# A change to a kernel

A Trainium2 kernel in raw Bass for eight cores. Each change is traced through the code before it is run; then its result is given, and at the end why.

## The inputs

From the reference program:

~~~python
kernel_name = 'mk_seq_postln_d1_jaxref_2048_bf9530'
def setup_inputs(seed: int = 0):
    np.random.seed(seed)
    _w = jnp.asarray
    def _L0_attn_setup():
        import jax, jax.numpy as jnp
        import numpy as np
        D_MODEL = 2048
        N_HEADS = 32
        N_KV_HEADS = 8
        HEAD_DIM = D_MODEL // N_HEADS
        ROPE_THETA = 10000.0
        def _build_rope_cache(seq_len, head_dim, theta):
            half = head_dim // 2
            inv_freq = 1.0 / theta ** (jnp.arange(half, dtype=jnp.float32) / half)
            pos = jnp.arange(seq_len, dtype=jnp.float32)
            freqs = jnp.outer(pos, inv_freq)
            return (jnp.cos(freqs), jnp.sin(freqs))
        def _apply_rope(x, cos, sin):
            x_even = x[..., ::2]
            x_odd = x[..., 1::2]
            c = cos[None, None]
            s = sin[None, None]
            rot_even = x_even * c - x_odd * s
            rot_odd = x_even * s + x_odd * c
            return jnp.stack((rot_even, rot_odd), axis=-1).reshape(x.shape)
        key = jax.random.key(seed)
        k0, k1, k2, k3, k4 = jax.random.split(key, 5)
        B, S = (2, 2048)
        scale = 0.02
        x = jax.random.normal(k0, (B, S, D_MODEL), dtype=jnp.float32)
        Wq = jax.random.normal(k1, (D_MODEL, N_HEADS * HEAD_DIM), dtype=jnp.float32) * scale
        Wk = jax.random.normal(k2, (D_MODEL, N_KV_HEADS * HEAD_DIM), dtype=jnp.float32) * scale
        Wv = jax.random.normal(k3, (D_MODEL, N_KV_HEADS * HEAD_DIM), dtype=jnp.float32) * scale
        Wo = jax.random.normal(k4, (D_MODEL, D_MODEL), dtype=jnp.float32) * scale
        return {'x': x, 'Wq': Wq, 'Wk': Wk, 'Wv': Wv, 'Wo': Wo}
    _L0_attn_in = _L0_attn_setup()
    def _L0_ffn_setup():
        import jax, jax.numpy as jnp
        import numpy as np
        DIM = 2048
        HID = 5632
        ZERO_POINT = 128.0
        def _qlinear(x, wq, scale):
            W = (wq.astype(jnp.float32) - ZERO_POINT) * scale[:, None]
            return jnp.einsum('bsd,hd->bsh', x, W)
        key = jax.random.key(seed)
        ks = jax.random.split(key, 7)
        B, S = (4, 2048)
        sg = jax.random.uniform(ks[1], (HID,)) * (0.02 / np.sqrt(DIM)) + 0.0001
        su = jax.random.uniform(ks[3], (HID,)) * (0.02 / np.sqrt(DIM)) + 0.0001
        sd = jax.random.uniform(ks[5], (DIM,)) * (0.02 / np.sqrt(HID)) + 0.0001
        return {'x': jax.random.normal(ks[0], (B, S, DIM), dtype=jnp.float32), 'wq_gate': jax.random.randint(ks[2], (HID, DIM), 0, 256, dtype=jnp.int32), 's_gate': sg, 'wq_up': jax.random.randint(ks[4], (HID, DIM), 0, 256, dtype=jnp.int32), 's_up': su, 'wq_down': jax.random.randint(ks[6], (DIM, HID), 0, 256, dtype=jnp.int32), 's_down': sd}
    _L0_ffn_in = _L0_ffn_setup()
    _d = {
        "L0_attn_x": _L0_attn_in["x"],
        "L0_attn_Wq": _L0_attn_in["Wq"],
        "L0_attn_Wk": _L0_attn_in["Wk"],
        "L0_attn_Wv": _L0_attn_in["Wv"],
        "L0_attn_Wo": _L0_attn_in["Wo"],
        "L0_ffn_wq_gate": _L0_ffn_in["wq_gate"],
        "L0_ffn_s_gate": _L0_ffn_in["s_gate"],
        "L0_ffn_wq_up": _L0_ffn_in["wq_up"],
        "L0_ffn_s_up": _L0_ffn_in["s_up"],
        "L0_ffn_wq_down": _L0_ffn_in["wq_down"],
        "L0_ffn_s_down": _L0_ffn_in["s_down"],
    }
    _x0 = _d["L0_attn_x"]
    _d["L0_attn_x"] = jax.random.normal(jax.random.fold_in(jax.random.key(seed), 1), (4, 2048, 2048), dtype=_x0.dtype)
    del _x0
    return _d
~~~

## The kernel

This version passes the check below. Parts that the changes do not touch are left out, as marked.

~~~python
import os
import numpy as np
import ml_dtypes
from contextlib import ExitStack
import concourse.bass as bass
import concourse.mybir as mybir
from concourse.bass_utils import run_bass_kernel_spmd
F32 = mybir.dt.float32
BF16 = mybir.dt.bfloat16
I32 = mybir.dt.int32
AF = mybir.ActivationFunctionType
ALU = mybir.AluOpType
B, S, D = 4, 2048, 2048
NHQ, NKV, HD = 32, 8, 64
HID = 5632
THETA = 10000.0
EPS = 1e-5
ND = D // 128
NH = HID // 128
NO = 1024
NT = 8
GRP = 11
NG = NH // GRP
EXPB = -24.0
KB = 1024
_EVEN = [h for h in range(NHQ) if (h // 4) % 2 == 0]
_ODD = [h for h in range(NHQ) if (h // 4) % 2 == 1]
SLOT_HEADS = []
# ... lines 29 to 31 left out
NP = NHQ // 2
UNITS = []
for _b, _us in ((0, [[(0, 0)], [(1, 0)], [(2, 1), (6, 3)], [(3, 1), (7, 3)], [(4, 2), (5, 2)]]),
                (1, [[(_k, 0)] for _k in range(10)] + [[(10, 1), (14, 3)], [(11, 1), (15, 3)],
                                                       [(12, 2), (13, 2)]])):
    for _us1 in _us:
        _segs, _o = [], 0
        for _kc, _lo in _us1:
            _segs.append((_kc, _lo, _o, 512 - 128 * _lo))
            _o += 512 - 128 * _lo
        UNITS.append((_b, _segs, _us1[0][0] // 2 >= 4 * _b))
NU = len(UNITS)
BLOCK = [range(0, 5), range(5, 18)]
MASKED = [u for u in range(NU) if UNITS[u][2]]
NM = len(MASKED)
R = 8
PV_AT = {0: (1, (13, 14)), 1: (1, (15, 16, 17)), 2: (0, (15, 16, 17)), 6: (0, (0, 1)), 7: (1, (0, 1, 2)),
         8: (0, (2, 3, 4)), 9: (1, (3, 4)), 11: (1, (5,)), 13: (0, (5, 6, 7, 8)), 14: (1, (6, 7, 8)),
         15: (1, (9, 10, 11, 12)), 16: (0, (9, 10, 11, 12, 13, 14))}
Q_AT = {0: (0, 3), 1: (3, 4), 2: (4, 5), 3: (5, 8), 4: (8, 12), 5: (12, 16), 6: (16, 19), 8: (19, 20),
        9: (20, 22), 10: (22, 25), 11: (25, 29), 12: (29, 32)}
Q_FIRST = (8, 11)
WO_AT = {4: (0, 4), 5: (4, 8), 6: (8, 11), 8: (11, 12), 9: (12, 14), 10: (14, 17), 11: (17, 21), 12: (21, 24),
         13: (24, 25), 14: (25, 26), 17: (26, 30)}
def _pv_order():
    order = []
    for p in range(NP + 1):
        for u in sorted(PV_AT):
            turn, units = PV_AT[u]
            pp = p - 1 if units[0] > u else p
            if 0 <= pp < NP:
                order += [(pp, w, turn) for w in units]
    return order
PV_ORDER = _pv_order()
PV_POS = {k: i for i, k in enumerate(PV_ORDER)}
PV_UNIT = {(p, u): 1 + max(PV_POS[p, u, k] for k in range(2)) for p in range(NP) for u in range(NU)}
PV_BLOCK = {(p, b): max(PV_UNIT[p, u] for u in BLOCK[b]) for p in range(NP) for b in range(2)}
PV_FIRST = {(p, b): min(PV_POS[p, u, k] for u in BLOCK[b] for k in range(2)) for p in range(NP) for b in range(2)}
SEQ = [(0, 0), (1, 0), (0, 1), (1, 1)] + [(c, th) for c in range(2, NH) for th in range(2)]
DONE = [max(q for q, s in enumerate(SEQ) if s[0] == c) + 1 for c in range(NH)]
WBANK = [6, 7, 0, 1, 2, 3, 4, 5]
def _own_positions(half):
    return np.concatenate([np.arange((2 * s + half) * 128, (2 * s + half + 1) * 128) for s in range(NT)])
def build_program():
    nc = bass.Bass("TRN2", target_bir_lowering=False)
    x_d = nc.dram_tensor("x", [4, 128, ND * 512], F32, kind="ExternalInput").ap()
    xt_d = nc.dram_tensor("xt", [NT, 128, D], F32, kind="ExternalInput").ap()
    wq_d = nc.dram_tensor("wq", [16, 128, 2048], F32, kind="ExternalInput").ap()
    wk_d = nc.dram_tensor("wk", [8, 128, 1024], F32, kind="ExternalInput").ap()
    wv_d = nc.dram_tensor("wv", [8, 128, 1024], F32, kind="ExternalInput").ap()
    wo_d = nc.dram_tensor("wo", [4, 128, ND * 512], F32, kind="ExternalInput").ap()
    wg_d = nc.dram_tensor("wg", [NH, 128, 2048], I32, kind="ExternalInput").ap()
    wu_d = nc.dram_tensor("wu", [NH, 128, 2048], I32, kind="ExternalInput").ap()
    wd_d = nc.dram_tensor("wd", [NH, 128, 2048], I32, kind="ExternalInput").ap()
    sg_d = nc.dram_tensor("sg", [128, NH], F32, kind="ExternalInput").ap()
    su_d = nc.dram_tensor("su", [128, NH], F32, kind="ExternalInput").ap()
    sd_d = nc.dram_tensor("sd", [128, D], F32, kind="ExternalInput").ap()
    id_d = nc.dram_tensor("ident", [128, 128], F32, kind="ExternalInput").ap()
    ck_d = nc.dram_tensor("ck", [128, S], F32, kind="ExternalInput").ap()
    sk_d = nc.dram_tensor("sk", [128, S], F32, kind="ExternalInput").ap()
    msk_d = nc.dram_tensor("msk", [128, 256], F32, kind="ExternalInput").ap()
    out_d = nc.dram_tensor("out", [NT, 128, D], F32, kind="ExternalOutput").ap()
    st = ExitStack()
    with st:
        arena = st.enter_context(nc.sbuf_tensor("arena", [128, 206 * KB], mybir.dt.uint8))
        base0 = 16512
        def at(name, off, cols, dt):
            return nc.alloc_sbuf_tensor_at(name, [128, cols], dt, offset=base0 + off)
        def sem(name):
            return st.enter_context(nc.semaphore(name))
# ... lines 102 to 112 left out
        A_ = 6 * KB
        Xf = at("Xf", A_, ND * S, BF16)
        X32 = at("X32", A_, NT * D, F32)
        T_ = A_ + 64 * KB
        Ck = at("Ck", T_, S, F32)
        Sk = at("Sk", T_ + 8 * KB, S, F32)
        K_ = T_ + 16 * KB
        kT = at("kT", K_, 4 * S, BF16)
        SdB = at("SdB", K_ + 8 * KB, D, F32)
        O_ = K_ + 16 * KB
        Wk = at("Wk", O_, ND * 512, BF16)
        Wv = at("Wv", O_ + 16 * KB, ND * 512, BF16)
        AoT = at("AoT", O_, 16 * NO, BF16)
        V_ = O_ + 32 * KB
        Vst = at("Vst", V_, 16 * 768, BF16)
        Xn = [at(f"Xn{i}", V_ + 16 * KB + i * 4 * KB, D, BF16) for i in range(2)]
        At = [at(f"At{i}", V_ + i * 2 * KB, NO, BF16) for i in range(GRP)]
        E_ = V_ + 24 * KB
        ExpT = at("ExpT", E_, R * 1024, BF16)
        Tmp = [at(f"Tmp{i}", E_ + 12 * KB + i * 2 * KB, 512, F32) for i in range(2)]
        L_ = E_ + 16 * KB
        Wq = [at(f"Wq{i}", L_ + (i + 1) * 4 * KB, 2048, BF16) for i in range(3)]
        qT = [at(f"qT{i}", L_ + 16 * KB + i * 2 * KB, NO, BF16) for i in range(2)]
        Sh = [at(f"Sh{i}", L_ + 20 * KB + i * 2 * KB, 512, F32) for i in range(2)]
        T1 = [at(f"T1{i}", L_ + 24 * KB + i * 2 * KB, 512, F32) for i in range(2)]
        Pc = [at(f"Pc{i}", L_ + i * 2 * KB, 512, F32) for i in range(2)]
        Tr = at("Tr", L_ + 28 * KB, 512, F32)
        RB = at("RB", L_ + 30 * KB, 512, F32)
        Xb = at("Xb", L_, ND * NO, BF16)
        Woa = [at(f"Woa{i}", o, 12 * 512, BF16) for i, o in enumerate((L_ + 4 * KB, K_, V_, E_))]
        Wob = [at(f"Wob{i}", o, 4 * 512, BF16)
               for i, o in enumerate((L_ + 24 * KB, K_ + 12 * KB, V_ + 12 * KB, E_ + 12 * KB))]
        Wg = [at(f"Wg{i}", o, 2048, BF16) for i, o in enumerate((T_, T_ + 8 * KB, K_))]
# ... lines 146 to 148 left out
        with ExitStack() as ps:
            Bk = [ps.enter_context(nc.psum_tensor(f"Bk{i}", [128, 512], F32)) for i in range(8)]
        with ExitStack() as ps:
            Ps = [ps.enter_context(nc.psum_tensor(f"Ps{i}", [128, 1024], F32)) for i in range(2)]
            Po = [ps.enter_context(nc.psum_tensor(f"Po{i}", [128, 512], F32)) for i in range(2)]
            Pq = [ps.enter_context(nc.psum_tensor(f"Pq{i}", [128, 512], F32)) for i in range(2)]
        with ExitStack() as ps:
            Pt = [ps.enter_context(nc.psum_tensor(f"Pt{i}", [128, 1024], BF16)) for i in range(8)]
        s_scal, s_const, s_sd = (sem(n) for n in ("scal", "const", "sd"))
# ... lines 158 to 162 left out
        s_wq = [sem(f"wq{i}") for i in range(3)]
        s_xt = [sem(f"xt{i}") for i in range(4)]
        s_wo = [sem(f"wo{i}") for i in range(4)]
        s_wob = [sem(f"wob{i}") for i in range(4)]
        s_wg = [sem(f"wg{i}") for i in range(3)]
        s_wu = [sem(f"wu{i}") for i in range(3)]
        s_wd = [sem(f"wd{i}") for i in range(GRP)]
        s_one, s_k, s_v, s_q, s_vcp, s_sh, s_t1, s_ss, s_rd = (
            sem(n) for n in ("one", "k", "v", "q", "vcp", "sh", "t1", "ss", "rd"))
        s_s, s_e, s_m, s_pv, s_qh, s_wh, s_po, s_nt, s_norm = (
            sem(n) for n in ("s", "e", "m", "pv", "qh", "wh", "po", "nt", "norm"))
        s_y, s_res, s_bn, s_ag, s_sq, s_rs, s_nb, s_xn, s_tp, s_xbv, s_xba, s_xf = (
            sem(n) for n in ("y", "res", "bn", "ag", "sq", "rs", "nb", "xn", "tp", "xbv", "xba", "xf"))
        s_dg, s_du, s_dd, s_g, s_u, s_silu, s_a, s_dn, s_tm, s_ev, s_o, s_oh, s_out = (
            sem(n) for n in ("dg", "du", "dd", "g", "u", "silu", "a", "dn", "tm", "ev", "o", "oh", "outs"))
        Xf3 = Xf[:].rearrange("p (d t) -> p d t", t=S)
        def pe_k(t, nb, j, dcs):
            for dc in dcs:
                mm = t.matmul(Bk[j][:], Wk[:, dc * 512 + j * 128: dc * 512 + (j + 1) * 128],
                              Xf[:, dc * S + nb * 512: dc * S + (nb + 1) * 512],
                              start=(dc == 0), stop=(dc == 15))
            return mm
        def pe_v(t, nb, tt, bank, dcs):
            for dc in dcs:
                mm = t.matmul(Bk[bank][:],
                              Xf[:, dc * S + nb * 512 + tt * 128: dc * S + nb * 512 + (tt + 1) * 128],
                              Wv[:, dc * 512:(dc + 1) * 512], start=(dc == 0), stop=(dc == 15))
            return mm
        def pe_q(t, p, b, out, dcs):
            for dc in dcs:
                rhs = Xf[:, dc * S + b * 1024: dc * S + (b + 1) * 1024].rearrange(
                    "p (s c) -> p s c", c=256)[:, :, 0:128]
                mm = t.matmul(out.rearrange("p (s c) -> p s c", c=128),
                              Wq[p % 3][:, dc * 128:(dc + 1) * 128], rhs,
                              start=(dc == 0), stop=(dc == 15))
            return mm
        def pe_kv(t):
            for pc in range(8):
# ... lines 201 to 208 left out
                for tt in range(4):
                    mm = pe_v(t, 0, tt, 4 + tt, dcs)
                    if pc == 7:
                        mm.then_inc(s_v, 1)
            for nb in (1, 2):
                for pc in range(4):
                    t.wait_ge(s_x[4 * (nb - 1) + pc], 16)
                    for tt in range(4):
                        if pc == 0:
                            t.wait_ge(s_vcp, 4 * (nb - 1) + tt + 1)
                        mm = pe_v(t, nb, tt, 4 + tt, range(4 * pc, 4 * pc + 4))
                        if pc == 3:
                            mm.then_inc(s_v, 1)
                for j in range(4):
                    t.wait_ge(s_t1, 4 * (nb - 1) + j + 1)
                    pe_k(t, nb, j, range(16)).then_inc(s_k, 1)
            for pc in range(4):
                t.wait_ge(s_x[8 + pc], 16)
            for j in range(4):
                t.wait_ge(s_t1, 8 + j + 1)
                pe_k(t, 3, j, range(16)).then_inc(s_k, 1)
            t.wait_ge(s_wq[0], 16)
            for b in range(2):
                t.wait_ge(s_vcp, 8 + b + 1)
                pe_q(t, 0, b, Bk[4 + b][:], range(16)).then_inc(s_q, 1)
            for tt in range(4):
                if tt < 2:
                    t.wait_ge(s_vcp, 8 + 2 + tt + 1)
                else:
                    t.wait_ge(s_t1, 16 + tt - 2 + 1)
                pe_v(t, 3, tt, (6, 7, 4, 5)[tt], range(16)).then_inc(s_v, 1)
        def act_kv(a):
            a.wait_ge(s_one, 1)
            for kc in range(16):
                bank = 4 + kc % 4 if kc < 12 else (6, 7, 4, 5)[kc - 12]
                a.wait_ge(s_v, kc + 1)
                src = Bk[bank][:].rearrange("p (g e c) -> p g e c", e=2, c=64)
                dst = Vst[:, kc * 768:(kc + 1) * 768].rearrange("p (g e c) -> p g e c", e=3, c=64)
                a.copy(dst[:, :, 0:3:2, :], src).then_inc(s_vcp, 1)
        def dve_rope_in(v, r, src, cos, w):
            if r >= 2:
                v.wait_ge(s_rd, r - 1)
            v.stream_shuffle(Sh[r % 2][:], src, [i ^ 1 for i in range(32)]).then_inc(s_sh, 1)
            v.tensor_tensor(T1[r % 2][:].rearrange("p (s c) -> p s c", c=w),
                            src.rearrange("p (s c) -> p s c", c=w), cos, ALU.mult).then_inc(s_t1, 1)
        def dve_rope_sin(v, r, sin, w):
            sh = Sh[r % 2][:].rearrange("p (s c) -> p s c", c=w)
            v.wait_ge(s_sh, r + 1)
            v.tensor_tensor(sh, sh, sin, ALU.mult).then_inc(s_ss, 1)
        def rope_add(eng, r, dst):
            eng.wait_ge(s_t1, r + 1)
            eng.wait_ge(s_ss, r + 1)
            eng.tensor_tensor(dst, T1[r % 2][:], Sh[r % 2][:], ALU.add).then_inc(s_rd, 1)
        def dve_q_in(v, p, b, src):
            v.wait_ge(s_q, 2 * p + b + 1)
            cos = Ck[:, b * 1024:(b + 1) * 1024].rearrange("p (s c) -> p s c", c=256)[:, :, 0:128]
            dve_rope_in(v, 16 + 2 * p + b, src, cos, 128)
        def dve_q_sin(v, p, b):
            sin = Sk[:, b * 1024:(b + 1) * 1024].rearrange("p (s c) -> p s c", c=256)[:, :, 0:128]
            dve_rope_sin(v, 16 + 2 * p + b, sin, 128)
        def q_add(eng, p, b):
            if p >= 2:
                eng.wait_ge(s_s, NU * (p - 1))
            rope_add(eng, 16 + 2 * p + b, qT[p % 2][:, b * 512:(b + 1) * 512])
        def dve_kv(v):
            v.memset(Vst[:].rearrange("p (k e c) -> p k e c", e=3, c=64)[:, :, 1:2, :],
                     1.0).then_inc(s_one, 1)
            for r in range(16):
                nb, j = r // 4, r % 4
                if j == 0:
                    v.wait_ge(s_tab[nb], 32)
                v.wait_ge(s_k, r + 1)
                cos = Ck[:, nb * 512:(nb + 1) * 512].rearrange("p (s c) -> p s c", c=512)
                sin = Sk[:, nb * 512:(nb + 1) * 512].rearrange("p (s c) -> p s c", c=512)
                dve_rope_in(v, r, Bk[j][:], cos, 512)
                dve_rope_sin(v, r, sin, 512)
                rope_add(v, r, kT[:, j * S + nb * 512: j * S + (nb + 1) * 512])
            for b in range(2):
                dve_q_in(v, 0, b, Bk[4 + b][:])
                dve_q_sin(v, 0, b)
                q_add(v, 0, b)
        def pe_scores(t, p, u):
            b, segs, masked = UNITS[u]
            n, gp = NU * p + u, p // 4
            if n >= 2:
                t.wait_ge(s_e, n - 1)
            if u == BLOCK[b][0]:
                t.wait_ge(s_rd, 16 + 2 * p + b + 1)
            for kc, lo, o, w in segs:
                for e in range(2):
                    mm = t.matmul(Ps[n % 2][:, e * 512 + o: e * 512 + o + w],
                                  kT[64 * e:64 * e + 64, gp * S + kc * 128: gp * S + (kc + 1) * 128],
                                  qT[p % 2][64 * e:64 * e + 64, b * 512 + lo * 128:(b + 1) * 512],
                                  start=True, stop=True)
            mm.then_inc(s_s, 1)
        def pe_pv(t, p, turn, units):
            gp = p // 4
            for u in units:
                b, segs, masked = UNITS[u]
                n, pos = NU * p + u, PV_POS[p, u, turn]
                if pos >= 1 and PV_ORDER[pos - 1][2] != turn:
                    t.wait_ge(s_pv, pos)
                if pos < PV_POS[p, u, 1 - turn]:
                    t.wait_ge(s_e, n + 1)
                    if masked:
                        t.wait_ge(s_m, NM * p + MASKED.index(u) + 1)
                if pos == PV_FIRST[p, b] and p + b >= 1:
                    t.wait_ge(s_po, 2 * (2 * p + b))
                for kc, lo, o, w in segs:
                    for r in range(2):
                        e = r ^ turn
                        rows = slice(64 * r, 64 * r + 64)
                        c = (n % R) * 1024 + e * 512 + o
                        v0 = kc * 768 + gp * 192 + 64 * e
                        mm = t.matmul(Po[e][:, lo * 128:512], Vst[rows, v0:v0 + 128], ExpT[rows, c:c + w],
                                      start=(pos == PV_FIRST[p, b]),
                                      stop=(pos + 1 == PV_BLOCK[p, b] and kc == segs[-1][0]))
                mm.then_inc(s_pv, 1)
        def pe_q_half(t, p, n):
            turn, dc = n // 16, n % 16
            for r in range(2):
                b = r ^ turn
                rows = slice(64 * r, 64 * r + 64)
                rhs = Xf[rows, dc * S + b * 1024: dc * S + (b + 1) * 1024].rearrange(
                    "p (s c) -> p s c", c=256)[:, :, 0:128]
                mm = t.matmul(Pq[b][:].rearrange("p (s c) -> p s c", c=128),
                              Wq[p % 3][rows, dc * 128:(dc + 1) * 128], rhs,
                              start=(n == 0), stop=(n == 31))
            return mm
        def pe_q_step(t, p, lo, hi):
            if lo == 0:
                t.wait_ge(s_wq[p % 3], 16 * (p // 3 + 1))
                if p >= 2:
                    t.wait_ge(s_t1, 16 + 2 * p)
            for n in range(lo, hi):
                if n == 16:
                    t.wait_ge(s_qh, p)
                mm = pe_q_half(t, p, n)
                if n == 15:
                    mm.then_inc(s_qh, 1)
                if n == 31:
                    mm.then_inc(s_q, 2)
        def pe_wo_half(t, n):
            turn, dc = n // 15, n % 15
            if n == 0:
                t.wait_ge(s_wo[0], 16)
                t.wait_ge(s_t1, 48)
                t.wait_ge(s_norm, 28)
            if n == 12:
                t.wait_ge(s_wob[0], 16)
            if n == 14:
                t.wait_ge(s_norm, 29)
            if n == 15:
                t.wait_ge(s_wh, 1)
            for r in range(2):
                tt = r ^ turn
                rows = slice(64 * r, 64 * r + 64)
                mm = t.matmul(Bk[WBANK[tt]][:], AoT[rows, dc * NO + tt * 128: dc * NO + (tt + 1) * 128],
                              wo_rows(0, dc)[rows, :], start=(n == 0), stop=False)
            if n % 15 == 14:
                mm.then_inc(s_wh, 1)
        def pe_attn(t):
            t.wait_ge(s_vcp, 16)
            for p in range(NP + 1):
                for u in range(NU):
                    if p < NP:
                        pe_scores(t, p, u)
                    if u in Q_FIRST and p < NP - 1:
                        pe_q_step(t, p + 1, *Q_AT[u])
                    if u in PV_AT:
                        turn, units = PV_AT[u]
                        pp = p - 1 if units[0] > u else p
                        if 0 <= pp < NP:
                            pe_pv(t, pp, turn, units)
                    if u in Q_AT and u not in Q_FIRST and p < NP - 1:
                        pe_q_step(t, p + 1, *Q_AT[u])
                    if u in WO_AT and p == NP - 1:
                        for n in range(*WO_AT[u]):
                            pe_wo_half(t, n)
        def act_attn(a):
            for p in range(NP):
                for u in range(NU):
                    n = NU * p + u
                    a.wait_ge(s_s, n + 1)
                    if n >= R:
                        a.wait_ge(s_pv, PV_UNIT[(n - R) // NU, (n - R) % NU])
                    a.activation(ExpT[:, (n % R) * 1024:(n % R + 1) * 1024], Ps[n % 2][:],
                                 AF.Exp, bias=np.float32(EXPB), scale=np.float32(0.125)).then_inc(s_e, 1)
        def dve_mask(v, p, u):
            b, segs, masked = UNITS[u]
            n = NU * p + u
            v.wait_ge(s_e, n + 1)
            parts = ExpT[:, (n % R) * 1024:(n % R + 1) * 1024].rearrange("p (e i c) -> p e i c", e=2, c=128)
            odd = [kc % 2 for kc, lo, o, w in segs]
            if len(segs) == 1:
                parts = parts[:, :, 0:1, :]
                m = Msk[:, odd[0] * 128:odd[0] * 128 + 128].unsqueeze(1).unsqueeze(1).to_broadcast([128, 2, 1, 128])
            elif odd[0] == odd[1]:
                parts = parts[:, :, 0:4:3, :]
                m = Msk[:, odd[0] * 128:odd[0] * 128 + 128].unsqueeze(1).unsqueeze(1).to_broadcast([128, 2, 2, 128])
            else:
                parts = parts[:, :, 0:3:2, :]
                m = Msk[:].rearrange("p (i c) -> p i c", c=128).unsqueeze(1).to_broadcast([128, 2, 2, 128])
            v.tensor_tensor(parts, parts, m, ALU.mult).then_inc(s_m, 1)
        def dve_release(v, p, b):
            it = 2 * p + b
            v.wait_ge(s_pv, PV_BLOCK[p, b])
            if it >= 1:
                v.wait_ge(s_norm, it)
            for e in range(2):
                v.tensor_copy(Pc[e][:], Po[e][:]).then_inc(s_po, 1)
        def dve_recip(v, p, b):
            it = 2 * p + b
            v.wait_ge(s_po, 2 * it + 2)
            v.transpose(Tr[0:64, :], Pc[0][64:128, :]).then_inc(s_nt, 1)
            v.transpose(Tr[64:128, :], Pc[1][0:64, :]).then_inc(s_nt, 1)
            v.wait_ge(s_nt, 4 * it + 2)
            v.reciprocal(R16[:], Tr[:].rearrange("p (j c) -> p j c", c=32)[:, :, 0:1]).then_inc(s_nt, 1)
            v.wait_ge(s_nt, 4 * it + 3)
            v.transpose(RB[:].rearrange("p (j c) -> p j c", c=32),
                        R16[:].unsqueeze(2).to_broadcast([128, 16, 32])).then_inc(s_nt, 1)
        def norm_mul(eng, p, b):
            it = 2 * p + b
            o = p * NO + b * 512
            eng.wait_ge(s_po, 2 * it + 2)
            eng.wait_ge(s_nt, 4 * it + 4)
            eng.tensor_tensor(AoT[0:64, o:o + 512], Pc[0][0:64, :], RB[0:64, :], ALU.mult)
            eng.tensor_tensor(AoT[64:128, o:o + 512], Pc[1][64:128, :], RB[64:128, :],
                              ALU.mult).then_inc(s_norm, 1)
        def dve_attn(v):
            v.wait_ge(s_const, 32)
            for p in range(NP):
                dve_mask(v, p, 0)
                dve_mask(v, p, 1)
                if p >= 1:
                    dve_release(v, p - 1, 1)
                    dve_recip(v, p - 1, 1)
                for u in range(2, 5):
                    dve_mask(v, p, u)
                dve_release(v, p, 0)
                dve_recip(v, p, 0)
                if p < NP - 1:
                    dve_q_in(v, p + 1, 0, Pq[0][:])
                dve_mask(v, p, 13)
                if p < NP - 1:
                    dve_q_sin(v, p + 1, 0)
                dve_mask(v, p, 14)
                if p < NP - 1:
                    dve_q_in(v, p + 1, 1, Pq[1][:])
                for u in range(15, 18):
                    dve_mask(v, p, u)
                if p < NP - 1:
                    dve_q_sin(v, p + 1, 1)
            dve_release(v, NP - 1, 1)
            dve_recip(v, NP - 1, 1)
            norm_mul(v, NP - 1, 1)
        def pool_attn(g):
            for p in range(NP):
                if p >= 1:
                    g.wait_ge(s_rd, 16 + 2 * p + 2)
                    norm_mul(g, p - 1, 1)
                if p < NP - 1:
                    g.wait_ge(s_q, 2 * (p + 2))
                    if p + 4 < NP:
                        g.dma_start(Wq[(p + 4) % 3][:], wq_d[p + 4]).then_inc(s_wq[(p + 4) % 3], 16)
                    if p == NP - 2:
                        g.dma_start(Woa[0][:], wo_d[0, :, 0:12 * 512]).then_inc(s_wo[0], 16)
                norm_mul(g, p, 0)
                if p < NP - 1:
                    g.wait_ge(s_norm, 2 * p + 1)
                    q_add(g, p + 1, 0)
                    q_add(g, p + 1, 1)
        def pe_tr(t, tt):
            t.wait_ge(s_xn, tt + 1)
            for hf in range(2):
                bank = WBANK[(tt - hf) % 8]
                if hf == 1 and tt == 0:
                    t.wait_ge(s_res, 24)
                if hf == 1 and tt >= 1:
                    t.wait_ge(s_xbv, tt)
                for i in range(8):
                    dc = 8 * hf + i
                    mm = t.transpose(Pt[bank][:, i * 128:(i + 1) * 128],
                                     Xn[tt % 2][:, dc * 128:(dc + 1) * 128], Ident[:])
                mm.then_inc(s_tp, 1)
        def wo_rows(fq, dc):
            return Woa[fq][:, dc * 512:(dc + 1) * 512] if dc < 12 else Wob[fq][:, (dc - 12) * 512:(dc - 11) * 512]
        def pe_wo_tile(t, fq, tt, dcs):
            for dc in dcs:
                mm = t.matmul(Bk[WBANK[tt]][:], AoT[:, dc * NO + tt * 128: dc * NO + (tt + 1) * 128],
                              wo_rows(fq, dc), start=(dc == 0), stop=(dc == 15))
            return mm
        def pe_wo(t):
            t.wait_ge(s_const, 32)
            for k in range(32):
                fq, tt = k // 8, k % 8
                if tt == 0:
                    t.wait_ge(s_wo[fq], 16)
                    t.wait_ge(s_wob[fq], 16)
                if k == 0:
                    t.wait_ge(s_norm, 31)
                    t.wait_ge(s_wh, 2)
                if k == 2:
                    t.wait_ge(s_e, NU * NP)
                if k == 4:
                    t.wait_ge(s_norm, 32)
                if fq >= 1:
                    t.wait_ge(s_res, k - 7)
                if k == 31:
                    t.wait_ge(s_xba, 1)
                pe_wo_tile(t, fq, tt, range(15 if k < 2 else 0, 16)).then_inc(s_y, 1)
                if fq == 3 and tt >= 2:
                    pe_tr(t, tt - 2)
        def act_wo(a):
# ... lines 523 to 537 left out
        def act_xb(a, tt):
            a.wait_ge(s_tp, 2 * tt + 2)
            a.copy(Xb[:].rearrange("p (d t) -> p d t", t=NO)[:, 8:16, tt * 128:(tt + 1) * 128],
                   Pt[WBANK[(tt - 1) % 8]][:].rearrange("p (d t) -> p d t", t=128)).then_inc(s_xba, 1)
        def dve_xb(v, tt):
            v.wait_ge(s_tp, 2 * tt + 1)
            v.tensor_copy(Xb[:].rearrange("p (d t) -> p d t", t=NO)[:, 0:8, tt * 128:(tt + 1) * 128],
                          Pt[WBANK[tt]][:].rearrange("p (d t) -> p d t", t=128)).then_inc(s_xbv, 1)
        def dve_stats(v, n, tt, fq):
            k = 32 * n + 4 * tt + fq
            v.bn_stats(Stat[:, (4 * tt + fq) * 6:(4 * tt + fq + 1) * 6],
                       X32[:, tt * D + fq * 512: tt * D + (fq + 1) * 512]).then_inc(s_bn, 1)
        def dve_mean(v, n, tt, count):
            v.wait_ge(s_bn, count)
            v.bn_aggr(Mv[:, 2 * tt:2 * tt + 2],
                      Stat[:, 24 * tt:24 * tt + 24]).then_inc(s_ag, 1)
        def dve_rstd(v, n, tt):
            v.wait_ge(s_sq, 8 * n + tt + 1)
            v.reciprocal(Rstd[:, tt:tt + 1], Sd1[:, tt:tt + 1]).then_inc(s_rs, 1)
            v.wait_ge(s_rs, 8 * n + tt + 1)
            v.scalar_tensor_tensor(Nb[:, tt:tt + 1], Mv[:, 2 * tt:2 * tt + 1], -1.0,
                                   Rstd[:, tt:tt + 1], ALU.mult, ALU.mult).then_inc(s_nb, 1)
        def dve_deq(v, w, s_w, n, s_done):
            v.wait_ge(s_w, 16 * n)
            v.tensor_scalar(w[:], w[:], -128.0, 0.0, ALU.add, ALU.add).then_inc(s_done, 1)
        def dve_deq_gu(v, c):
            dve_deq(v, Wg[c % 3], s_wg[c % 3], c // 3 + 1, s_dg)
            dve_deq(v, Wu[c % 3], s_wu[c % 3], c // 3 + 1, s_du)
        def dve_wo(v):
            for k in range(32):
# ... lines 568 to 571 left out
                v.wait_ge(s_y, k + 1)
                v.tensor_tensor(xs, Bk[WBANK[tt]][:], xs, ALU.add).then_inc(s_res, 1)
                v.wait_ge(s_res, k + 1)
                dve_stats(v, 0, tt, fq)
# ... lines 576 to 585 left out
        def pe_gu(t, q, w, s_done, s_free, out, s_sig):
            c, th = SEQ[q]
            t.wait_ge(s_done, c + 1)
            if q >= 2:
                t.wait_ge(s_free, q - 1)
            for dc in range(16):
                mm = t.matmul(out[:], w[:, dc * 128:(dc + 1) * 128],
                              Xb[:, dc * NO + th * 512: dc * NO + (th + 1) * 512],
                              start=(dc == 0), stop=(dc == 15))
            mm.then_inc(s_sig, 1)
# ... lines 596 to 642 left out
        def dve_ffn(v):
            v.wait_ge(s_scal, 32)
            for q, (c, th) in enumerate(SEQ):
# ... lines 646 to 652 left out
                v.scalar_tensor_tensor(At[c % GRP][:, th * 512:(th + 1) * 512], Bk[2 * (q % 2) + 1][:],
                                       Su[:, c:c + 1], Gs[q % 2][:], ALU.mult, ALU.mult).then_inc(s_a, 1)
                if q < 4:
                    for tt in (2 * q, 2 * q + 1):
                        v.wait_ge(s_xn, tt + 1)
                        xs = X32[:, tt * D:(tt + 1) * D]
                        v.tensor_scalar(xs, xs, Mv[:, 2 * tt:2 * tt + 1], Rstd[:, tt:tt + 1],
                                        ALU.subtract, ALU.mult).then_inc(s_xf, 1)
                if q == 1:
                    dve_deq(v, Wd[0], s_wd[0], 1, s_dd)
                    dve_deq_gu(v, 2)
                if q == 3:
                    dve_deq(v, Wd[1], s_wd[1], 1, s_dd)
                if c >= 2 and th == 0:
                    dve_deq(v, Wd[c % GRP], s_wd[c % GRP], g + 1, s_dd)
                    if c < NH - 1:
# ... lines 669 to 675 left out
                for i in range(32):
# ... lines 677 to 681 left out
                    v.tensor_tensor(Tmp[k % 2][:], Bk[4 + k % 4][:], SdB[:, fq * 512:(fq + 1) * 512],
                                    ALU.mult).then_inc(s_tm, 1)
                    v.wait_ge(s_tm, k + 1)
                    v.tensor_tensor(xs, xs, Tmp[k % 2][:], ALU.add).then_inc(s_ev, 1)
                    if last:
                        v.wait_ge(s_ev, k + 1)
                        dve_stats(v, 1, tt, fq)
                        if fq == 3:
                            dve_mean(v, 1, tt, 32 + i + 1)
                        if fq == 0 and tt >= 1:
                            dve_rstd(v, 1, tt - 1)
            tt = NT - 1
            dve_rstd(v, 1, tt)
            xs = X32[:, tt * D:tt * D + D // 2]
            v.tensor_scalar(xs, xs, Mv[:, 2 * tt:2 * tt + 1], Rstd[:, tt:tt + 1],
                            ALU.subtract, ALU.mult).then_inc(s_oh, 1)
        block = st.enter_context(nc.Block())
        @block.tensor
        def _(t):
            pe_kv(t)
            pe_attn(t)
            pe_wo(t)
            pe_ffn(t)
        @block.scalar
        def _(a):
            act_kv(a)
            act_attn(a)
            act_wo(a)
            act_ffn(a)
        @block.vector
        def _(v):
            dve_kv(v)
            dve_attn(v)
            dve_wo(v)
            dve_ffn(v)
        @block.gpsimd
        def _(g):
            for pc in range(8):
# ... lines 720 to 723 left out
                g.dma_start(Wv[:, pc * 1024:(pc + 1) * 1024], wv_d[pc]).then_inc(s_wv[pc], 16)
            for nb in range(1, 4):
                for pc in range(4):
                    g.dma_start(Xf3[:, 4 * pc:4 * pc + 4, nb * 512:(nb + 1) * 512],
                                x_d[nb, :, pc * 2048:(pc + 1) * 2048].rearrange("p (d t) -> p d t", t=512)
                                ).then_inc(s_x[4 * (nb - 1) + pc], 16)
            g.dma_start(Msk[:], msk_d).then_inc(s_const, 16)
            g.dma_start(Ident[:], id_d).then_inc(s_const, 16)
            for p in range(4):
                if p == 3:
                    g.wait_ge(s_q, 2)
                g.dma_start(Wq[p % 3][:], wq_d[p]).then_inc(s_wq[p % 3], 16)
            pool_attn(g)
            g.wait_ge(s_rd, 48)
            g.dma_start(Wob[0][:], wo_d[0, :, 12 * 512:]).then_inc(s_wob[0], 16)
            g.wait_ge(s_s, NU * NP)
            g.dma_start(Woa[1][:], wo_d[1, :, 0:12 * 512]).then_inc(s_wo[1], 16)
            g.dma_start(Wob[1][:], wo_d[1, :, 12 * 512:]).then_inc(s_wob[1], 16)
            g.wait_ge(s_pv, len(PV_ORDER))
            for fq in (2, 3):
                g.dma_start(Woa[fq][:], wo_d[fq, :, 0:12 * 512]).then_inc(s_wo[fq], 16)
                g.dma_start(Wob[fq][:], wo_d[fq, :, 12 * 512:]).then_inc(s_wob[fq], 16)
            for c in range(3):
                if c == 0:
                    g.wait_ge(s_rd, 48)
                elif c == 2:
                    g.wait_ge(s_y, 16)
# ... lines 751 to 753 left out
            for c in range(NH):
# ... lines 755 to 759 left out
                n = c + 2
                if c >= 1 and n < NH:
                    g.dma_start(Wg[n % 3][:], wg_d[n]).then_inc(s_wg[n % 3], 16)
                    g.dma_start(Wu[n % 3][:], wu_d[n]).then_inc(s_wu[n % 3], 16)
        @block.sync
        def _(sy):
            for nb in range(4):
                if nb == 0:
                    sy.wait_ge(s_x0[6], 16)
                if nb == 1:
                    sy.wait_ge(s_x[3], 16)
                cs = slice(nb * 512, (nb + 1) * 512)
                sy.dma_start(Ck[:, cs], ck_d[:, cs]).then_inc(s_tab[nb], 16)
                sy.dma_start(Sk[:, cs], sk_d[:, cs]).then_inc(s_tab[nb], 16)
            for dst, src in ((Sg, sg_d), (Su, su_d)):
                sy.dma_start(dst[:], src).then_inc(s_scal, 16)
            sy.wait_ge(s_q, 32)
            sy.wait_ge(s_wo[0], 16)
            for fq in range(4):
                sy.dma_start(X32[:].rearrange("p (t d) -> p t d", d=D)[:, :, fq * 512:(fq + 1) * 512],
# ... lines 780 to 793 left out
def _place(out, core, o):
    out[core // 2, _own_positions(core % 2), :] = np.asarray(o, np.float32).reshape(NO, D)
def _rope_tables(positions):
    half = 32
    inv = (1.0 / THETA ** (np.arange(half, dtype=np.float32) / half)).astype(np.float32)
    pos = np.asarray(positions, dtype=np.float32)
    fr = np.outer(inv, pos).astype(np.float32)
    c = np.cos(fr).astype(np.float32)
    s = np.sin(fr).astype(np.float32)
    C = np.repeat(c, 2, axis=0)
    Sm = np.stack([-s, s], 1).reshape(64, -1)
    return np.ascontiguousarray(np.tile(C, (2, 1))), np.ascontiguousarray(np.tile(Sm, (2, 1)))
_PROG_CACHE = {}
def kernel(L0_attn_x, L0_attn_Wq, L0_attn_Wk, L0_attn_Wv, L0_attn_Wo,
           L0_ffn_wq_gate, L0_ffn_s_gate, L0_ffn_wq_up, L0_ffn_s_up,
           L0_ffn_wq_down, L0_ffn_s_down):
    x = np.asarray(L0_attn_x, np.float32)
    Wq = np.asarray(L0_attn_Wq, np.float32)
    Wk = np.asarray(L0_attn_Wk, np.float32)
    Wv = np.asarray(L0_attn_Wv, np.float32)
# ... lines 814 to 821 left out
    consts = {
        "wq": np.ascontiguousarray(
            Wq[:, perm].reshape(16, 128, 16, 128).transpose(2, 1, 0, 3).reshape(16, 128, 2048)),
        "wk": np.ascontiguousarray(Wk.reshape(8, 2, 128, 512).transpose(0, 2, 1, 3).reshape(8, 128, 1024)),
        "wv": np.ascontiguousarray(Wv.reshape(8, 2, 128, 512).transpose(0, 2, 1, 3).reshape(8, 128, 1024)),
# ... lines 827 to 833 left out
        "sd": np.ascontiguousarray(np.tile(s_d[None, :], (128, 1))),
# ... lines 835 to 838 left out
    for core in range(8):
# ... lines 840 to 857 left out
    for core in range(8):
# ... lines 859 to 861 left out
~~~

## The check

Each version is built for the chip and then run in the instruction-level simulator with its race detector on. The run must end, and the outputs must be finite and agree with the reference within bounds. A version can fail by a data race, a semaphore race, a deadlock, NaN or inf, wrong values, a read of memory that it has not written, or a refusal by the build. The simulator fills memory that was never written with NaN and refuses most reads of bytes that still belong to an earlier tile. The race detector takes semaphore waits and drains, with what follows from them, as order. Queue order serves between TensorE's matmuls and transposes, except in the row-tile case below; on another engine it does not order a compute instruction's write after an earlier compute instruction's read, whatever the distance. It also counts as data races, when nothing orders them, two engines on one PSUM bank and 32-partition quadrant, reads included; two matmuls from different row tiles of one tiling mode into one bank and quadrant; and two Pool instructions in which different Q7 cores both read or both write the same 16 partitions, the cores being counted from each operand's start partition. A wait on an engine's compute instruction covers its earlier compute instructions. Most reads of SBUF or PSUM bytes last written under another tensor's name are refused, padding included.

## Change 1, to the kernel above

~~~diff
--- before.py
+++ after.py
@@ -45,12 +45,11 @@
 MASKED = [u for u in range(NU) if UNITS[u][2]]
 NM = len(MASKED)
 R = 8
-PV_AT = {0: (1, (13, 14)), 1: (1, (15, 16, 17)), 2: (0, (15, 16, 17)), 6: (0, (0, 1)), 7: (1, (0, 1, 2)),
-         8: (0, (2, 3, 4)), 9: (1, (3, 4)), 11: (1, (5,)), 13: (0, (5, 6, 7, 8)), 14: (1, (6, 7, 8)),
-         15: (1, (9, 10, 11, 12)), 16: (0, (9, 10, 11, 12, 13, 14))}
-Q_AT = {0: (0, 3), 1: (3, 4), 2: (4, 5), 3: (5, 8), 4: (8, 12), 5: (12, 16), 6: (16, 19), 8: (19, 20),
-        9: (20, 22), 10: (22, 25), 11: (25, 29), 12: (29, 32)}
-Q_FIRST = (8, 11)
+PV_AT = {0: (1, (13, 14, 15)), 2: (0, (15, 16)), 3: (1, (16, 17)), 4: (0, (17,)), 6: (0, (0, 1)),
+         7: (1, (0, 1, 2, 3)), 9: (0, (2, 3, 4)), 10: (1, (4,)), 12: (1, (5,)), 13: (0, (5, 6, 7, 8)),
+         14: (1, (6, 7, 8, 9)), 15: (1, (10, 11, 12)), 16: (0, (9, 10, 11, 12, 13, 14))}
+Q_AT = {0: (0, 2), 1: (2, 6), 2: (6, 8), 3: (8, 9), 4: (9, 13), 5: (13, 16), 6: (16, 18), 7: (18, 19),
+        8: (19, 22), 9: (22, 23), 10: (23, 25), 11: (25, 30), 12: (30, 32)}
 WO_AT = {4: (0, 4), 5: (4, 8), 6: (8, 11), 8: (11, 12), 9: (12, 14), 10: (14, 17), 11: (17, 21), 12: (21, 24),
          13: (24, 25), 14: (25, 26), 17: (26, 30)}
 def _pv_order():
@@ -255,21 +254,20 @@
             sh = Sh[r % 2][:].rearrange("p (s c) -> p s c", c=w)
             v.wait_ge(s_sh, r + 1)
             v.tensor_tensor(sh, sh, sin, ALU.mult).then_inc(s_ss, 1)
-        def rope_add(eng, r, dst):
-            eng.wait_ge(s_t1, r + 1)
-            eng.wait_ge(s_ss, r + 1)
-            eng.tensor_tensor(dst, T1[r % 2][:], Sh[r % 2][:], ALU.add).then_inc(s_rd, 1)
+        def dve_rope_add(v, r, dst):
+            v.wait_ge(s_t1, r + 1)
+            v.wait_ge(s_ss, r + 1)
+            v.tensor_tensor(dst, T1[r % 2][:], Sh[r % 2][:], ALU.add).then_inc(s_rd, 1)
         def dve_q_in(v, p, b, src):
             v.wait_ge(s_q, 2 * p + b + 1)
             cos = Ck[:, b * 1024:(b + 1) * 1024].rearrange("p (s c) -> p s c", c=256)[:, :, 0:128]
             dve_rope_in(v, 16 + 2 * p + b, src, cos, 128)
-        def dve_q_sin(v, p, b):
+        def dve_q_out(v, p, b):
             sin = Sk[:, b * 1024:(b + 1) * 1024].rearrange("p (s c) -> p s c", c=256)[:, :, 0:128]
             dve_rope_sin(v, 16 + 2 * p + b, sin, 128)
-        def q_add(eng, p, b):
             if p >= 2:
-                eng.wait_ge(s_s, NU * (p - 1))
-            rope_add(eng, 16 + 2 * p + b, qT[p % 2][:, b * 512:(b + 1) * 512])
+                v.wait_ge(s_s, NU * (p - 1))
+            dve_rope_add(v, 16 + 2 * p + b, qT[p % 2][:, b * 512:(b + 1) * 512])
         def dve_kv(v):
             v.memset(Vst[:].rearrange("p (k e c) -> p k e c", e=3, c=64)[:, :, 1:2, :],
                      1.0).then_inc(s_one, 1)
@@ -282,11 +280,10 @@
                 sin = Sk[:, nb * 512:(nb + 1) * 512].rearrange("p (s c) -> p s c", c=512)
                 dve_rope_in(v, r, Bk[j][:], cos, 512)
                 dve_rope_sin(v, r, sin, 512)
-                rope_add(v, r, kT[:, j * S + nb * 512: j * S + (nb + 1) * 512])
+                dve_rope_add(v, r, kT[:, j * S + nb * 512: j * S + (nb + 1) * 512])
             for b in range(2):
                 dve_q_in(v, 0, b, Bk[4 + b][:])
-                dve_q_sin(v, 0, b)
-                q_add(v, 0, b)
+                dve_q_out(v, 0, b)
         def pe_scores(t, p, u):
             b, segs, masked = UNITS[u]
             n, gp = NU * p + u, p // 4
@@ -373,14 +370,12 @@
                 for u in range(NU):
                     if p < NP:
                         pe_scores(t, p, u)
-                    if u in Q_FIRST and p < NP - 1:
-                        pe_q_step(t, p + 1, *Q_AT[u])
                     if u in PV_AT:
                         turn, units = PV_AT[u]
                         pp = p - 1 if units[0] > u else p
                         if 0 <= pp < NP:
                             pe_pv(t, pp, turn, units)
-                    if u in Q_AT and u not in Q_FIRST and p < NP - 1:
+                    if u in Q_AT and p < NP - 1:
                         pe_q_step(t, p + 1, *Q_AT[u])
                     if u in WO_AT and p == NP - 1:
                         for n in range(*WO_AT[u]):
@@ -394,10 +389,10 @@
                         a.wait_ge(s_pv, PV_UNIT[(n - R) // NU, (n - R) % NU])
                     a.activation(ExpT[:, (n % R) * 1024:(n % R + 1) * 1024], Ps[n % 2][:],
                                  AF.Exp, bias=np.float32(EXPB), scale=np.float32(0.125)).then_inc(s_e, 1)
-        def dve_mask(v, p, u):
+        def pool_mask(g, p, u):
             b, segs, masked = UNITS[u]
             n = NU * p + u
-            v.wait_ge(s_e, n + 1)
+            g.wait_ge(s_e, n + 1)
             parts = ExpT[:, (n % R) * 1024:(n % R + 1) * 1024].rearrange("p (e i c) -> p e i c", e=2, c=128)
             odd = [kc % 2 for kc, lo, o, w in segs]
             if len(segs) == 1:
@@ -409,7 +404,7 @@
             else:
                 parts = parts[:, :, 0:3:2, :]
                 m = Msk[:].rearrange("p (i c) -> p i c", c=128).unsqueeze(1).to_broadcast([128, 2, 2, 128])
-            v.tensor_tensor(parts, parts, m, ALU.mult).then_inc(s_m, 1)
+            g.tensor_tensor(parts, parts, m, ALU.mult).then_inc(s_m, 1)
         def dve_release(v, p, b):
             it = 2 * p + b
             v.wait_ge(s_pv, PV_BLOCK[p, b])
@@ -427,57 +422,46 @@
             v.wait_ge(s_nt, 4 * it + 3)
             v.transpose(RB[:].rearrange("p (j c) -> p j c", c=32),
                         R16[:].unsqueeze(2).to_broadcast([128, 16, 32])).then_inc(s_nt, 1)
-        def norm_mul(eng, p, b):
+        def dve_norm(v, p, b):
             it = 2 * p + b
             o = p * NO + b * 512
-            eng.wait_ge(s_po, 2 * it + 2)
-            eng.wait_ge(s_nt, 4 * it + 4)
-            eng.tensor_tensor(AoT[0:64, o:o + 512], Pc[0][0:64, :], RB[0:64, :], ALU.mult)
-            eng.tensor_tensor(AoT[64:128, o:o + 512], Pc[1][64:128, :], RB[64:128, :],
-                              ALU.mult).then_inc(s_norm, 1)
+            dve_recip(v, p, b)
+            v.wait_ge(s_nt, 4 * it + 4)
+            v.tensor_tensor(AoT[0:64, o:o + 512], Pc[0][0:64, :], RB[0:64, :], ALU.mult)
+            v.tensor_tensor(AoT[64:128, o:o + 512], Pc[1][64:128, :], RB[64:128, :],
+                            ALU.mult).then_inc(s_norm, 1)
         def dve_attn(v):
-            v.wait_ge(s_const, 32)
             for p in range(NP):
-                dve_mask(v, p, 0)
-                dve_mask(v, p, 1)
                 if p >= 1:
                     dve_release(v, p - 1, 1)
-                    dve_recip(v, p - 1, 1)
+                    dve_norm(v, p - 1, 1)
+                dve_release(v, p, 0)
+                if p < NP - 1:
+                    for b in range(2):
+                        dve_q_in(v, p + 1, b, Pq[b][:])
+                    for b in range(2):
+                        dve_q_out(v, p + 1, b)
+                dve_norm(v, p, 0)
+            dve_release(v, NP - 1, 1)
+            dve_norm(v, NP - 1, 1)
+        def pool_attn(g):
+            g.wait_ge(s_const, 32)
+            for p in range(NP):
+                for u in range(2):
+                    pool_mask(g, p, u)
+                if p == NP - 1:
+                    g.wait_ge(s_rd, 48)
+                    g.dma_start(Wob[0][:], wo_d[0, :, 12 * 512:]).then_inc(s_wob[0], 16)
                 for u in range(2, 5):
-                    dve_mask(v, p, u)
-                dve_release(v, p, 0)
-                dve_recip(v, p, 0)
-                if p < NP - 1:
-                    dve_q_in(v, p + 1, 0, Pq[0][:])
-                dve_mask(v, p, 13)
-                if p < NP - 1:
-                    dve_q_sin(v, p + 1, 0)
-                dve_mask(v, p, 14)
-                if p < NP - 1:
-                    dve_q_in(v, p + 1, 1, Pq[1][:])
-                for u in range(15, 18):
-                    dve_mask(v, p, u)
-                if p < NP - 1:
-                    dve_q_sin(v, p + 1, 1)
-            dve_release(v, NP - 1, 1)
-            dve_recip(v, NP - 1, 1)
-            norm_mul(v, NP - 1, 1)
-        def pool_attn(g):
-            for p in range(NP):
-                if p >= 1:
-                    g.wait_ge(s_rd, 16 + 2 * p + 2)
-                    norm_mul(g, p - 1, 1)
+                    pool_mask(g, p, u)
                 if p < NP - 1:
                     g.wait_ge(s_q, 2 * (p + 2))
-                    if p + 4 < NP:
-                        g.dma_start(Wq[(p + 4) % 3][:], wq_d[p + 4]).then_inc(s_wq[(p + 4) % 3], 16)
-                    if p == NP - 2:
-                        g.dma_start(Woa[0][:], wo_d[0, :, 0:12 * 512]).then_inc(s_wo[0], 16)
-                norm_mul(g, p, 0)
-                if p < NP - 1:
-                    g.wait_ge(s_norm, 2 * p + 1)
-                    q_add(g, p + 1, 0)
-                    q_add(g, p + 1, 1)
+                if p + 4 < NP:
+                    g.dma_start(Wq[(p + 4) % 3][:], wq_d[p + 4]).then_inc(s_wq[(p + 4) % 3], 16)
+                if p == NP - 2:
+                    g.dma_start(Woa[0][:], wo_d[0, :, 0:12 * 512]).then_inc(s_wo[0], 16)
+                for u in range(13, 18):
+                    pool_mask(g, p, u)
         def pe_tr(t, tt):
             t.wait_ge(s_xn, tt + 1)
             for hf in range(2):
@@ -734,8 +718,6 @@
                     g.wait_ge(s_q, 2)
                 g.dma_start(Wq[p % 3][:], wq_d[p]).then_inc(s_wq[p % 3], 16)
             pool_attn(g)
-            g.wait_ge(s_rd, 48)
-            g.dma_start(Wob[0][:], wo_d[0, :, 12 * 512:]).then_inc(s_wob[0], 16)
             g.wait_ge(s_s, NU * NP)
             g.dma_start(Woa[1][:], wo_d[1, :, 0:12 * 512]).then_inc(s_wo[1], 16)
             g.dma_start(Wob[1][:], wo_d[1, :, 12 * 512:]).then_inc(s_wob[1], 16)
~~~

### Trace

1. Hunks in order.
 - Tables: new `PV_AT` and `Q_AT`, `Q_FIRST` removed. This re-times PV (Po, banks 4 and 5; `s_pv`, `s_po`) and Q (Pq, banks 6 and 7; `s_q`, `s_qh`).
 - Rope helpers: `q_add` folds into `dve_q_out`; the pair adds move from Pool to DVE (Sh, T1, qT, `s_rd`).
 - `pe_attn`: Q always follows PV.
 - `pool_mask`: the mask moves from DVE to Pool (ExpT, Msk, `s_m`).
 - `dve_norm`: recip plus the two multiplies on DVE (Pc, RB, AoT, `s_norm`).
 - `dve_attn` and `pool_attn`: reordered; the `s_const` wait moves to Pool; the `Wob[0]` DMA moves inside Pool's p=15.
 - Main Pool body: old `Wob[0]` lines removed.

2. Are the tables complete? Turn 0: 0,1 at slot 6; 2,3,4 at 9; 5-8 at 13; 9-14 at 16; 15,16 at 2; 17 at 4. Turn 1: 0-3 at 7; 4 at 10; 5 at 12; 6-9 at 14; 10-12 at 15; 13-15 at 0; 16,17 at 3. That is 18 units in each turn. `units[0] > u` sends slots 0, 2, 3 and 4 to the previous pair and the rest to the current one, matching `_pv_order`. `Q_AT` runs 0-2-6-8-9-13-16-18-19-22-23-25-30-32 without a gap. n=15 falls at slot 5 and n=16 at slot 6, with `t.wait_ge(s_qh, p)` between turns.

3. Do Po accumulation groups stay separate? Block 0 of a pair occupies slots 6, 7, 9 and 10; block 1 slots 12 to 16 and then 0 to 4 of the next iteration. No interleaving. `start=(pos == PV_FIRST[p, b])` fires on unit 0 (turn 0) and unit 5 (turn 1). Each has one segment with lo=0, so `start` clears and writes all 512 columns once per bank. A multi-segment first unit would have set `start` twice in a bank; that is not the case. Last positions are unit 4 turn 1 and unit 17 turn 0; both r iterations get `stop`.

4. Can different row tiles meet in one Po bank? Turn 0 maps row tile r to Po[r], turn 1 to Po[1-r]. Every turn change has `t.wait_ge(s_pv, pos)`. Same-turn neighbours (slot 4 then 6, 10 then 12, 14 then 15) keep r on the same bank when the turn is equal. Slots 6 and 12 also wait `s_po` at 2*(2p+b), hence for both copies of every earlier block. DVE's `Po` reads are therefore finished before the next `start`.

5. Does the eight-slot ExpT ring deadlock? Exp n waits for PV of n-8, and scores n waits for exp n-2, so unit w must finish by slot w+9. Last slots: 0 and 1 at 7; 2 and 3 at 9; 4 at 10; 5 at 13 (limit 14); 6 at 14 (limit 15); 7 and 8 at 14; 9 to 12 at 16; 13 and 14 at 18; 15 at 20; 16 at 21; 17 at 22 (limit 26). All hold.
 PV itself also needs exp: slot 12 needs unit 5, so old 15, done at slot 2. Slot 13 needs 6, 7 and 8, so old 16 and 17 (slots 3 and 4) and unit 0 (slot 7). Slot 15 needs 10-12, so 2-4, done by 10. Slot 16 needs 13 and 14, so 5 and 6, done by 14. Slot 0 needs 15, so 7; slot 3 needs 17, so 9, done at 16. No cycle.

6. Do masks match? MASKED is units 0-4 and 13-17, NM=10. Pool emits 0,1,2,3,4,13..17 for each p, the numbering `NM * p + MASKED.index(u) + 1` expects. PE waits `s_m` at a unit's first PV position, before either turn reads. ACT's reuse of the slot waits `s_pv`, which follows `s_m`. Msk is covered by `g.wait_ge(s_const, 32)`. Operands are SBUF, all 128 partitions from 0, so each Q7 core stays on its own sixteen; the Trainium skill's GPSIMD page bars only PSUM. Msk's declaration is left out; its views have matching shapes (2,1,128) and (2,2,128).

7. Does Pool's mid-loop `s_q` wait block its masks? Pair p+1's Q ends at slot 12, giving `s_q` = 2(p+2), the awaited value. Of pair p's masks, slots up to 12 need only 0-4, already issued. Masks 13 and 14 are first needed at slot 16. At p=15 Pool waits `s_rd` 48, met by DVE's outer iteration 14, then loads `Wob[0]`; PE needs it at slot 9 (n=12), where no masks after 4 are required. `Wob[0]` overlays T1 (L_+24 KiB); `s_rd` 48 covers the final adds. `Woa[0]` overlays Wq and is issued after `s_q` 32.

8. Does DVE order close a cycle with PE? Middle p=7: release(6,1) needs slot 4; PE's slot 6 needs that release. Next release(7,0) needs slot 10; PE's slot 12 needs it. Then q_in(8) needs `s_q` from slot 12, whose PV only needed the release. q_out(8) needs `s_s` 126, long met. Iteration 8, slot 0 needs `s_rd` 33, slot 5 needs 34. `pe_q_step` for pair 9 waits `s_t1` 34, both done by then. First trip: release(0,0) has no `s_norm` wait, none needed. Last: iteration 16 finishes pair 15's PV, and release(15,1) follows.

9. Do two q_in before two q_out overwrite Sh or T1? For r=18 and 19 the halves are 0 and 1. r=18 waits `s_rd` 17, r=19 waits 18, so previous adds are finished. Then the sin multiply waits `s_sh`, and the add waits `s_t1` and `s_ss`. qT[p%2] rewriting waits `s_s` NU*(p-1), covering its previous reader pair p-2. The paired order is sound.

10. The Trainium skill's VectorE page says a DRAIN does not make a same-engine read-after-write safe, so DVE waits matter. Pc: `dve_recip` waits `s_po`. Rewriting Pc waits `s_norm` at `it`, covering the multiplies and RB's last read. Tr reuse follows the `s_nt` 4it+3 wait, R16 reuse the 4it+4 wait; RB reads also follow 4it+4. The uncounted first multiply precedes the counted second on the same engine, which the wait covers. Each pair of multiply inputs starts in one quadrant, 0 or 2.

11. Downstream: `s_norm` is now incremented in order by DVE alone. n=0 needs 28, through (13,1); n=14 at slot 10 needs 29, done at the end of iteration 14; `pe_wo` needs 31 then 32. AoT's overlay of Wk and Wv is written only after `s_pv`. Xf and bank reuse still ride on `s_q` 32, `s_t1` 48 and `s_norm` 32. The left-out parts of `pe_kv`, `act_wo`, `dve_wo`, the ffn functions and `kernel` are not guessed at.

12. No fault was found. The riskiest new access is Pool's in-place ExpT mask, closed by `t.wait_ge(s_m, NM * p + MASKED.index(u) + 1)` and ACT's `s_pv` wait; the tightest schedule, unit 5 finishing at slot 13 of 14, still clears. The forecast is a pass.

Verdict before the run: it passes the check (chance of passing: 92 in 100).

### Result

The version passed the check. It also gave the right result on a Trainium2 chip.

## Why change 1 passed

A near version failed with a data race:

~~~text
RaceCondition: Single-core race (core 0)
WRITE(Pc0_90) without proper synchronization with prior op READ(Pc0_90) which is DVE instruction #88, but this WRITE is only synchronized with DVE instructions through #87.
Prior Instruction I-11921 : DVE TensorTensor out=[dt.bfloat16@AoT_63_set:[[16384, 64], [1, 512]]] in=[dt.float32@Pc0_90_set:[[512, 64], [1, 512]], dt.float32@RB_93_set:[[512, 64], [1, 512]]] op=AluOpType.mult 
Current Instruction I-11924 : DVE TensorCopy out=[dt.float32@Pc0_90_set:[[512, 128], [1, 512]]] in=[dt.float32@Po0_set:[[512, 128], [1, 512]]]  update:S[po]++1
~~~

From that version to this one:

~~~diff
--- before.py
+++ after.py
@@ -409,4 +409,6 @@
             it = 2 * p + b
             v.wait_ge(s_pv, PV_BLOCK[p, b])
+            if it >= 1:
+                v.wait_ge(s_norm, it)
             for e in range(2):
                 v.tensor_copy(Pc[e][:], Po[e][:]).then_inc(s_po, 1)
~~~

The change puts the two `AoT` multiplies, which read `Pc`, on DVE, the engine that later rewrites `Pc` by `v.tensor_copy(Pc[e][:], Po[e][:])`. The checker's stated rule is that queue order does not order a write after an earlier read on a non-TensorE engine, so a semaphore wait or an explicit drain must. The kept line `v.wait_ge(s_norm, it)` does it: the second multiply carries `.then_inc(s_norm, 1)`, and a wait on an engine's compute instruction covers its earlier compute instructions, so the uncounted first multiply is covered as well.

The near version lacks that line. Counting DVE instructions from 1: `dve_kv` gives 73, `dve_release(v, 0, 0)` 75, two `dve_q_in` 79, two `dve_q_out` 83, `dve_recip` 87. So #88 is the first multiply of `dve_norm(v, 0, 0)`, the `Pc0` and `RB` read the message names (I-11921), and the write I-11924 is likely the first copy of `dve_release(v, 0, 1)`. The order reaches only #87, the `RB` transpose, which the `s_nt` wait covers.

In the earlier kernel the same wait joined DVE's copy to multiplies on Pool; the last pair of multiplies ran on DVE, with no copy after it. The near version on the chip: not run.

The trace in hindsight. Step 10 decided it: it names the `s_norm` wait at `it` as what covers the multiplies and `RB`'s last read, and adds that the uncounted first multiply is covered by the counted second. Step 12 instead ranked the `ExpT` mask riskiest. The pass settles the schedule doubts of steps 5 and 8, whose recounted slots (units 5 and 6 one slot inside their limits) agree with the tables. `Msk`'s declaration and the left-out functions were noted, not relied on.

To carry over. When a change moves a buffer's last reader onto the engine that rewrites the buffer, keep a semaphore wait from that read to the rewrite, since the checker does not take queue order there as order, and check that its increment sits on the last read or on a later compute instruction of that engine.
